# Rescheduling the output-weight hi/lo split across the Scalar, GpSimd and Vector engines, and moving the residual load to the Scalar engine's DMA queue

A Trainium2 kernel in raw Bass, reviewed for correctness before it was run.

## The reference

~~~python
import numpy as np
import jax
import jax.numpy as jnp
def _softmax(x, axis=-1):
    return jax.nn.softmax(x, axis=axis)
def _gelu(x):
    return jax.nn.gelu(x, approximate=True)
def _silu(x):
    return jax.nn.silu(x)
def _sigmoid(x):
    return jax.nn.sigmoid(x)
def _layernorm(x, axis=-1, eps=1e-05):
    m = jnp.mean(x, axis=axis, keepdims=True)
    v = jnp.var(x, axis=axis, keepdims=True)
    return (x - m) / jnp.sqrt(v + eps)
def _scatter_add(tgt, idx, src, axis=0):
    return tgt.at[idx].add(src)
def _segment_sum(src, seg, n):
    return jax.ops.segment_sum(src, seg, n)
kernel_name = 'mk_seq_postln_d1_jaxref_r8_743b20'
def setup_inputs(seed: int=0):
    np.random.seed(seed)
    _w = jnp.asarray
    def _L0_attn_setup():
        import jax, jax.numpy as jnp
        import numpy as np
        B, S, D = (2, 128, 512)
        H, KVH, HD = (32, 8, 128)
        GROUPS = H // KVH
        LAT, LH = (128, 32)
        THETA = 10000.0
        SCALE = 1.0 / float(np.sqrt(HD))
        def _rope_cos_sin(seq_len, head_dim, theta):
            inv_freq = 1.0 / theta ** (jnp.arange(0, head_dim, 2, dtype=jnp.float32) / head_dim)
            t = jnp.arange(seq_len, dtype=jnp.float32)
            freqs = jnp.outer(t, inv_freq)
            emb = jnp.concatenate([freqs, freqs], axis=-1)
            return (jnp.cos(emb), jnp.sin(emb))
        def _rotate_half(x):
            h = x.shape[-1] // 2
            return jnp.concatenate([-x[..., h:], x[..., :h]], axis=-1)
        def _apply_rope(x, cos, sin):
            return x * cos[None, None] + _rotate_half(x) * sin[None, None]
        def _causal_attn(q, k, v, scale):
            s = jnp.einsum('bhqd,bhkd->bhqk', q, k) * scale
            mask = jnp.tril(jnp.ones((q.shape[2], k.shape[2]), dtype=bool))
            s = jnp.where(mask[None, None], s, jnp.finfo(s.dtype).min)
            p = jax.nn.softmax(s, axis=-1)
            return jnp.einsum('bhqk,bhkd->bhqd', p, v)
        key = jax.random.key(seed)
        ks = jax.random.split(key, 9)
        sd = 0.02
        mk = lambda k, shape: jax.random.normal(k, shape, dtype=jnp.float32) * sd
        return {'hidden_states': jax.random.normal(ks[0], (B, S, D), dtype=jnp.float32), 'w_q': mk(ks[1], (D, H * HD)), 'w_k': mk(ks[2], (D, KVH * HD)), 'w_v': mk(ks[3], (D, KVH * HD)), 'w_o': mk(ks[4], (H * HD, D)), 'w_lq': mk(ks[5], (D, LAT)), 'w_lk': mk(ks[6], (LAT, LH * HD)), 'w_lv': mk(ks[7], (D, LH * HD)), 'w_lo': mk(ks[8], (LH * HD, D))}
    _L0_attn_in = _L0_attn_setup()
    def _L0_ffn_setup():
        import jax, jax.numpy as jnp
        import numpy as np
        R = 16
        LORA_ALPHA = 16
        SCALING = LORA_ALPHA / R
        key = jax.random.key(seed)
        kx, kr, ka = jax.random.split(key, 3)
        B, S, D, DO, E = (4, 256, 512, 512, 8)
        x = jax.random.normal(kx, (B, S, D), dtype=jnp.float32)
        bound_r = 1.0 / np.sqrt(D)
        route_w = jax.random.uniform(kr, (E, D), jnp.float32, -bound_r, bound_r)
        bound_a = 1.0 / np.sqrt(D)
        A = jax.random.uniform(ka, (E, R, D), jnp.float32, -bound_a, bound_a)
        kb = jax.random.fold_in(key, 7)
        Bw = jax.random.normal(kb, (E, DO, R), dtype=jnp.float32) * 0.02
        return {'x': x, 'route_w': route_w, 'A': A, 'Bw': Bw}
    _L0_ffn_in = _L0_ffn_setup()
    _d = {'L0_attn_hidden_states': _L0_attn_in['hidden_states'], 'L0_attn_w_q': _L0_attn_in['w_q'], 'L0_attn_w_k': _L0_attn_in['w_k'], 'L0_attn_w_v': _L0_attn_in['w_v'], 'L0_attn_w_o': _L0_attn_in['w_o'], 'L0_attn_w_lq': _L0_attn_in['w_lq'], 'L0_attn_w_lk': _L0_attn_in['w_lk'], 'L0_attn_w_lv': _L0_attn_in['w_lv'], 'L0_attn_w_lo': _L0_attn_in['w_lo'], 'L0_ffn_route_w': _L0_ffn_in['route_w'], 'L0_ffn_A': _L0_ffn_in['A'], 'L0_ffn_Bw': _L0_ffn_in['Bw']}
    _x0 = _d['L0_attn_hidden_states']
    _d['L0_attn_hidden_states'] = jax.random.normal(jax.random.fold_in(jax.random.key(seed), 1), (1, 1024, 512), dtype=_x0.dtype)
    del _x0
    return _d
def reference(L0_attn_hidden_states, L0_attn_w_q, L0_attn_w_k, L0_attn_w_v, L0_attn_w_o, L0_attn_w_lq, L0_attn_w_lk, L0_attn_w_lv, L0_attn_w_lo, L0_ffn_route_w, L0_ffn_A, L0_ffn_Bw):
    def _L0_attn_ref(hidden_states, w_q, w_k, w_v, w_o, w_lq, w_lk, w_lv, w_lo):
        import jax, jax.numpy as jnp
        import numpy as np
        B, S, D = (2, 128, 512)
        H, KVH, HD = (32, 8, 128)
        GROUPS = H // KVH
        LAT, LH = (128, 32)
        THETA = 10000.0
        SCALE = 1.0 / float(np.sqrt(HD))
        def _rope_cos_sin(seq_len, head_dim, theta):
            inv_freq = 1.0 / theta ** (jnp.arange(0, head_dim, 2, dtype=jnp.float32) / head_dim)
            t = jnp.arange(seq_len, dtype=jnp.float32)
            freqs = jnp.outer(t, inv_freq)
            emb = jnp.concatenate([freqs, freqs], axis=-1)
            return (jnp.cos(emb), jnp.sin(emb))
        def _rotate_half(x):
            h = x.shape[-1] // 2
            return jnp.concatenate([-x[..., h:], x[..., :h]], axis=-1)
        def _apply_rope(x, cos, sin):
            return x * cos[None, None] + _rotate_half(x) * sin[None, None]
        def _causal_attn(q, k, v, scale):
            s = jnp.einsum('bhqd,bhkd->bhqk', q, k) * scale
            mask = jnp.tril(jnp.ones((q.shape[2], k.shape[2]), dtype=bool))
            s = jnp.where(mask[None, None], s, jnp.finfo(s.dtype).min)
            p = jax.nn.softmax(s, axis=-1)
            return jnp.einsum('bhqk,bhkd->bhqd', p, v)
        x = hidden_states
        bsz, q_len, _ = x.shape
        q = (x @ w_q).reshape(bsz, q_len, H, HD).transpose(0, 2, 1, 3)
        k = (x @ w_k).reshape(bsz, q_len, KVH, HD).transpose(0, 2, 1, 3)
        v = (x @ w_v).reshape(bsz, q_len, KVH, HD).transpose(0, 2, 1, 3)
        lq = x @ w_lq
        lk = (lq @ w_lk).reshape(bsz, q_len, LH, HD).transpose(0, 2, 1, 3)
        lv = (x @ w_lv).reshape(bsz, q_len, LH, HD).transpose(0, 2, 1, 3)
        cos, sin = _rope_cos_sin(q_len, HD, THETA)
        q = _apply_rope(q, cos, sin)
        k = _apply_rope(k, cos, sin)
        lk = _apply_rope(lk, cos, sin)
        k = jnp.repeat(k, GROUPS, axis=1)
        v = jnp.repeat(v, GROUPS, axis=1)
        attn = _causal_attn(q, k, v, SCALE)
        lat = _causal_attn(q, lk, lv, SCALE)
        attn = attn.transpose(0, 2, 1, 3).reshape(bsz, q_len, H * HD)
        lat = lat.transpose(0, 2, 1, 3).reshape(bsz, q_len, LH * HD)
        return attn @ w_o + lat @ w_lo
    def _L0_ffn_ref(x, route_w, A, Bw):
        import jax, jax.numpy as jnp
        import numpy as np
        R = 16
        LORA_ALPHA = 16
        SCALING = LORA_ALPHA / R
        logits = jnp.einsum('bsd,ed->bse', x, route_w)
        topk_v, topk_idx = jax.lax.top_k(logits, 1)
        E = logits.shape[-1]
        route_weight = jax.nn.one_hot(topk_idx[..., 0], E, dtype=logits.dtype) * topk_v
        h = jnp.einsum('bsd,erd->bser', x, A)
        wh = route_weight[..., None] * h
        out = jnp.einsum('bser,eor->bso', wh, Bw) * SCALING
        return out
    x = L0_attn_hidden_states
    x = _layernorm(x + _L0_attn_ref(x, L0_attn_w_q, L0_attn_w_k, L0_attn_w_v, L0_attn_w_o, L0_attn_w_lq, L0_attn_w_lk, L0_attn_w_lv, L0_attn_w_lo), axis=-1)
    x = _layernorm(x + _L0_ffn_ref(x, L0_ffn_route_w, L0_ffn_A, L0_ffn_Bw), axis=-1)
    return x
_drawn_inputs = setup_inputs
def setup_inputs(seed=0):
    import zlib
    import numpy as np
    out = dict(_drawn_inputs(seed))
    spreads = {}
    factors = {'L0_attn_w_q': 5.613, 'L0_attn_w_k': 5.72, 'L0_attn_w_lq': 8.0, 'L0_attn_w_lk': 8.0}
    for name, (base, spread) in spreads.items():
        noise = np.random.default_rng([zlib.crc32(name.encode()), seed]).standard_normal(out[name].shape)
        drawn = base * np.exp(spread * noise) if base else spread * noise
        out[name] = jnp.asarray(drawn.astype(out[name].dtype))
    for name, factor in factors.items():
        out[name] = (out[name] * factor).astype(out[name].dtype)
    return out
~~~

## The kernel before

This version passed the check below.

Parts that the change does not touch are left out, as marked.

~~~python
from contextlib import ExitStack
import numpy as np
import concourse.bass as bass
from concourse import mybir
P = 128
F32 = mybir.dt.float32
F32R = mybir.dt.float32r
BF16 = mybir.dt.bfloat16
ALU = mybir.AluOpType
ACT = mybir.ActivationFunctionType
AX = mybir.AxisListType
S, D = 1024, 512
H, KVH, HD = 32, 8, 128
E, R = 8, 16
GROUPS = KVH
PAIRS = 2
CT = D // P
ST = S // P
HALF = HD // 2
EPS = 1e-5
MASKED = -1e30
STEPS = 4
TILES = STEPS * ST
CHUNKS = TILES // 2
LONG_BANKS = (0, 1)
SHORT_BANK = 2
T_BANKS = (3, 4, 5)
O_BANKS = (6, 7)
R_LAG = 3
EARLY, MID = 2, 1
EARLY_UNIT = 3
T_LAG = 4
LO_LAG = T_LAG + 1
PV_LONG, PV_SHORT = 1, 3
P_SLOTS = 3
P_COLS = 1152
RAW_SLOTS = 3
RAW_COLS = 1024
SEED = 1
LOADS = ("q0", "kv", "lv0", "oa0", "ob0", "q1", "lv1", "oa1", "ob1")
POOL_LO = ("q0", "k", "v", "lv0", "q1", "lv1")
SPLIT_LAST = {"q0": "q0", "kv": "v", "lv0": "lv0", "q1": "q1", "lv1": "lv1"}
OUT_PARTS = ("oa", "ob")
OUT_AFTER = (9, 11)
UNITS = (
    [("q", 0, 0), ("q", 0, 1), ("lk", 0, 0), ("v", 0), ("lk", 0, 1), ("v", 1), ("q", 1, 0), ("q", 1, 1), ("lk", 1, 0), ("v", 2), ("lk", 1, 1), ("v", 3), ("k", 0, 0), ("k", 0, 1), ("v", 4), ("v", 5), ("v", 6), ("v", 7)],
    [("q", 0, 0), ("q", 0, 1), ("lk", 0, 0), ("v", 0), ("lk", 0, 1), ("v", 1), ("q", 1, 0), ("q", 1, 1), ("lk", 1, 0), ("v", 2), ("lk", 1, 1), ("v", 3), ("v", 4), ("v", 5), ("v", 6), ("v", 7)],
)
ROPE_UNITS = tuple([u for u, x in enumerate(units) if x[0] != "v"] for units in UNITS)
ROPES = tuple(len(x) for x in ROPE_UNITS)
LN_TILES = ST // 2
ORDER = (4, 3, 5, 2, 6, 1, 7, 0)
HEADS_AT_ONCE = ((4, 3), (5, 2), (6, 1), (7, 0))
def tile_of(n):
    if n < 2 * ST:
        return n // ST, 1, ORDER[n % ST]
    return n % 4 // 2, 0, HEADS_AT_ONCE[n // 4 - ST // 2][n % 2]
OUT_ORDER = tuple(i for pair in HEADS_AT_ONCE for i in pair)
HEAD = {34: ((0, 0, 2),), 35: ((1, 0, 2), (2, 0, 2)), 36: ((0, 2, 4), (1, 2, 4))}
BEGUN = {y: last for heads in HEAD.values() for y, _, last in heads}
BANKS = 4
def chunk_after(n):
    return n // 4 * 2 + n % 2
def blocks_of_product(n):
    a, latent, i = tile_of(n)
    return 2 * (i // 2) + 2 if latent else i + 1
PV_BEFORE, PV_AFTER, O_SLOT = {}, {}, {}
for _n in range(2, TILES, 4):
    PV_AFTER[_n + 6] = (_n, 0, blocks_of_product(_n))
    O_SLOT[_n + 7] = _n
for _n in range(3, TILES, 4):
    PV_AFTER[_n + 7] = (_n, 0, blocks_of_product(_n))
    O_SLOT[_n + 8] = _n
SLOTS = max(O_SLOT) + 1
HI_LAG = 3
# ... lines 76 to 88 left out
UNITS_BEFORE = [sum(len(blocks_of(t)) for t in range(n)) for n in range(TILES + 1)]
T_UNITS = UNITS_BEFORE[-1]
def score_banks(n):
    return (SHORT_BANK,) if n % 2 else LONG_BANKS
def block_kernel(nc, xT, x, wlq, wq, wkv, wlk, wlv, wo, cos, sin, route_a, bwT, out):
    with ExitStack() as ctx:
        def sb(name, shape, dt=F32):
            return ctx.enter_context(nc.sbuf_tensor(name, shape, dt))
        def sem(name):
            return ctx.enter_context(nc.semaphore(name))
        ps = ctx.enter_context(nc.psum_tensor("ps", [P, 8, 512], F32))
# ... lines 100 to 108 left out
        probs = sb("probs", [P, P_SLOTS, P_COLS])
        acc = sb("acc", [P, ST, D])
        cos_t, sin_t = sb("cos_t", [P, S]), sb("sin_t", [P, S])
        ident = sb("ident", [P, P])
# ... lines 113 to 127 left out
        def raw_part(name):
            kind = name.rstrip("01")
            src = raw_of("kv" if kind in ("k", "v") else name).rearrange("p (c n) -> p c n", c=CT)
            return {"k": src[:, :, 0:HD], "v": src[:, :, HD:2 * HD]}.get(kind, src)
        q_w, k_w = parts("q"), parts("k")
        wo_w = [w[:, 1:3].rearrange("p a t d -> p (a t d)") for w in (val_hi, val_lo)]
        vals_w = [w[:, 1, 0:3 * CT * HD].rearrange("p (c n) -> p c n", c=CT) for w in (pt_hi, pt_lo)]
        names = """tab_in tab_turned tab_made wlq_in res_in wlk_in ffn_in const_made x_hi_made x_lo_made wlq_hi_made wlq_lo_made
            lq_mm lq_hi_made lq_lo_made w_hi w_lo_pool wo_hi wo_lo wlk_hi_made wlk_lo_made
            rope_mm val_mm val_hi_made val_lo_made
            rope_mul rope_add rope_hi rope_lo
# ... lines 139 to 146 left out
        def rope_base(g, pair, k):
            return g * sum(ROPES) + (pair * ROPES[0] + k)
        def load_landed(eng, g, name):
            i = LOADS.index(name)
            per_slot = len(LOADS) // RAW_SLOTS
            eng.wait_ge(raw_in[i % RAW_SLOTS], g * (16 * per_slot) + 16 * (i // RAW_SLOTS + 1))
        def output_weights(part, pair):
            return [raw_of(f"{OUT_PARTS[part]}{pair}")] + [w[:, 2 * D * part:2 * D * part + 2 * D] for w in wo_w]
        def output_step(step):
            latent, a = 1 - step // 2, step % 2
# ... lines 157 to 166 left out
        def raw_of(name):
            return raw[:, LOADS.index(name) % RAW_SLOTS, :]
        def roped(pair, r):
            kind, a, h = UNITS[pair][ROPE_UNITS[pair][r]]
            return [(k if kind == "k" else ql[:, a if kind == "q" else 2 + a, :])[:, 512 * h:512 * h + 512]
                    for k, ql in ((k_hi, ql_hi), (k_lo, ql_lo))]
        def probs_of(n):
            w, slot = P * (tile_of(n)[2] + 1), n // 2 % P_SLOTS
            return probs[:, slot, P_COLS - w:P_COLS] if n % 2 else probs[:, slot, 0:w]
        def wait_probs_free(eng, g, pair, n):
            before = n - 4 - n % 2
            if before >= 2:
                eng.wait_ge(q["turned"], per_pair(g, pair, T_UNITS, UNITS_BEFORE[before]))
            else:
                eng.wait_ge(q["rope_lo"], rope_base(g, pair, ROPES[pair] - P_SLOTS + n // 2 + 1))
        def scores_of(n):
            banks, w = score_banks(n), P * (tile_of(n)[2] + 1)
            return ps[:, banks[0]:banks[-1] + 1, 0:w // len(banks)]
        block = ctx.enter_context(nc.Block())
        @block.sync
        def _(sp):
            sp.dma_start(probs[:, 0, 0:512], wlq).then_inc(q["wlq_in"], 16)
            for c in range(CT):
                sp.dma_start(acc[:].rearrange("p t n -> p (t n)")[:, S * c:S * c + S], xT[:, S * c:S * c + S]
                             ).then_inc(x_in[c], 16)
            for slot, table in ((1, cos), (2, sin)):
                twice = probs[:, slot, 0:2 * ST * HALF].rearrange("p (t f d) -> p t f d", t=ST, f=2)
                for f in range(2):
                    sp.dma_start(twice[:, :, f, :], table).then_inc(q["tab_in"], 16)
            sp.wait_ge(q["x_lo_made"], CT)
            sp.dma_start(acc[:], x).then_inc(q["res_in"], 16)
            with sp.Fori(0, GROUPS) as g:
                for pair in range(PAIRS):
                    sp.wait_ge(q["wlk_lo_made"], SEED + per_pair(g, pair, 1, 0))
                    sp.dma_start(wlk_raw[:], wlk[g, pair]).then_inc(q["wlk_in"], 16)
                    for i, name in enumerate(LOADS):
                        if (i >= LOADS.index("q1")) != bool(pair):
                            continue
                        before = LOADS[i - RAW_SLOTS]
                        now = int(i >= RAW_SLOTS)
                        if before in SPLIT_LAST:
                            n = POOL_LO.index(SPLIT_LAST[before]) + 1
                            sp.wait_ge(q["w_lo_pool"], SEED + g * len(POOL_LO) + (n if now else 0))
                        else:
                            n = int(before[-1]) * 2 + (1 if before[:2] == "oa" else 2)
                            sp.wait_ge(q["wo_lo"], SEED + g * (PAIRS * 2) + (n if now else 0))
                        kind = name.rstrip("01")
                        src = {"q": lambda: wq[g, pair], "kv": lambda: wkv[g], "lv": lambda: wlv[g, pair],
                               "oa": lambda: wo[g, pair, 0], "ob": lambda: wo[g, pair, 1]}[kind]()
                        sp.dma_start(raw_of(name), src).then_inc(raw_in[i % RAW_SLOTS], 16)
            sp.wait_ge(q["wo_lo"], SEED + GROUPS * PAIRS * len(OUT_PARTS))
            sp.wait_ge(q["w_lo_pool"], SEED + GROUPS * len(POOL_LO))
            sp.dma_start(raw[:, 0, 0:CT * (E + E * R)], route_a).then_inc(q["ffn_in"], 16)
            sp.dma_start(raw[:, 1, 0:D], bwT).then_inc(q["ffn_in"], 16)
            for t in range(ST):
                sp.wait_ge(q["finished"], t + 1)
                sp.dma_start(out[:, t, :], acc[:, t, :]).then_inc(q["stored"], 16)
            sp.wait_ge(q["stored"], 16 * ST)
        @block.tensor
        def _(pe):
# ... lines 227 to 233 left out
            def latent_query():
                pe.wait_ge(q["wlq_lo_made"], 1)
                for c in range(CT):
                    pe.wait_ge(q["x_lo_made"], c + 1)
                    for n in range(2):
                        mm = three(ps[:, 4 + n, :],
# ... lines 240 to 250 left out
            def bank_read(g, pair, u):
                if UNITS[pair][u][0] == "v":
                    pe.wait_ge(q["val_lo_made"], per_pair(g, pair, ST, UNITS[pair][u][1] + 1))
                else:
                    pe.wait_ge(q["rope_mul"], rope_base(g, pair, ROPE_UNITS[pair].index(u) + 1))
            def unit(g, pair, u):
                kind, x = UNITS[pair][u][:2]
# ... lines 258 to 260 left out
                if kind == "v":
                    if x == 0:
                        pe.wait_ge(q["w_lo_pool"], SEED + g * len(POOL_LO) + (POOL_LO.index(f"lv{pair}") + 1))
                    n0 = HD if pair else 0
                    for c in range(CT):
# ... lines 266 to 269 left out
                if kind == "lk":
                    if (x, h) == (0, 0):
                        pe.wait_ge(q["wlk_lo_made"], SEED + per_pair(g, pair, 1, 1))
                    mm = three(ps[:, bank, :], [w[:, HD * x:HD * x + HD] for w in (wlk_hi, wlk_lo)],
                               [w[:, 512 * h:512 * h + 512] for w in (lq_hi, lq_lo)], True, True)
                else:
                    if (x, h) == (0, 0):
                        pe.wait_ge(q["w_lo_pool"], SEED + g * len(POOL_LO) + (POOL_LO.index(f"q{pair}" if kind == "q" else "k") + 1))
                    for c in range(CT):
                        mm = three(ps[:, bank, :], [w[:, c, HD * x:HD * x + HD] for w in (q_w if kind == "q" else k_w)],
                                   [w[:, c, 512 * h:512 * h + 512] for w in (x_hi, x_lo)], c == 0, c == CT - 1)
                mm.then_inc(q["rope_mm"], 1)
            def scores(g, pair, n):
                a, latent, i = tile_of(n)
                if n == 0:
                    pe.wait_ge(q["out_added"], SEED + per_pair(g, pair, ST, 0))
                if n in (0, ST, 2 * ST):
                    made = max(ropes_until(pair, "q", a), ropes_until(pair, "lk", a) if latent else 0,
# ... lines 288 to 329 left out
            def outputs(g, pair, y, step0, step1):
                t = OUT_ORDER[y]
                if step0 == 0:
# ... lines 333 to 336 left out
                    else:
                        pe.wait_ge(q["out_added"], SEED + per_pair(g, pair, ST, y - 3))
                for step in range(step0, step1):
                    if y == 0 and step < 2:
                        pe.wait_ge(q["wo_lo"], SEED + per_pair(g, pair, len(OUT_PARTS), step + 1))
                        pe.wait_ge(q["o_lo_made"], per_pair(g, pair, CHUNKS, ST // 2 * (step + 1)))
                    if step == 2:
# ... lines 344 to 346 left out
                if step1 == STEPS:
                    mm.then_inc(q["out_mm"], 1)
            pe.sem_inc(q["pv_mm"], SEED)
            pe.sem_inc(q["out_mm"], SEED)
            latent_query()
            pe.wait_ge(q["const_made"], 2)
# ... lines 353 to 379 left out
            for t in range(ST + 2):
                if t < ST:
# ... lines 382 to 384 left out
                    for c in range(CT):
                        mm = pe.transpose(ps[:, t % 2, P * c:P * c + P], acc[:, t, P * c:P * c + P], ident[:])
                    mm.then_inc(q["x1_turned"], 1)
                if t >= 2:
                    if t == 2:
                        pe.wait_ge(q["ffn_in"], 32)
                        pe.wait_ge(q["out_added"], SEED + GROUPS * PAIRS * ST)
                    pe.wait_ge(q["x1T_made"], t - 1)
                    for c in range(CT):
                        mm = pe.matmul(ps[:, 4 + (t - 2) // 2, 256 * (t % 2):256 * (t % 2) + E + E * R],
                                       probs[:].rearrange("p b n -> p (b n)")[:, 512 * ((t - 2) % 6) + P * c:512 * ((t - 2) % 6) + P * c + P],
                                       ra[:, c, :], start=c == 0 and t % 2 == 0, stop=c == CT - 1 and t % 2 == 1,
                                       skip_group_check=True)
                    mm.then_inc(q["logits_mm"], 1)
            for t in range(ST + 1):
                if t < ST:
                    pe.wait_ge(q["wh_made"], t + 1)
                    if t >= 2:
                        pe.wait_ge(q["whT_made"], t - 1)
                    pe.transpose(ps[:, t % 2, 0:P], raw[:, 2, P * t:P * t + P], ident[:]).then_inc(q["wh_turned"], 1)
                if t >= 1:
                    pe.wait_ge(q["whT_made"], t)
                    if t >= 3:
                        pe.wait_ge(q["y_added"], t - 2)
                    pe.matmul(ps[:, 2 + (t - 1) % 2, :], probs[:, 0, P * ((t - 1) % 2):P * ((t - 1) % 2) + P],
                              raw[:, 1, 0:D], start=True, stop=True).then_inc(q["y_mm"], 1)
        @block.scalar
        def _(act):
            def hi(dst, src):
                return nc.scalar.activation(dst, src, ACT.Copy)
            def weights_hi(g, name):
                load_landed(act, g, "kv" if name in ("k", "v") else name)
                hi(parts(name)[0], raw_part(name)).then_inc(q["w_hi"], 1)
            def output_hi(g, pair, n):
                m = chunk_after(n)
                act.wait_ge(q["pv_mm"], SEED + per_pair(g, pair, CHUNKS, m + 1))
                hi(output_part(n)[0], product_of(n)).then_inc(q["o_hi_made"], 1)
                if m in OUT_AFTER:
                    part = OUT_AFTER.index(m)
                    load_landed(act, g, f"{OUT_PARTS[part]}{pair}")
                    src, h, _ = output_weights(part, pair)
                    hi(h, src).then_inc(q["wo_hi"], 1)
            def probs_hi(g, pair, n):
                half, first, q0 = part_of_pt(n)
                dst = pt_hi[:, half, :].rearrange("p (j n) -> p j n", j=ST)
                for x, (b0, b1) in enumerate(blocks_of(n)):
                    u = UNITS_BEFORE[n] + x
                    act.wait_ge(q["turned"], per_pair(g, pair, T_UNITS, u + 1))
                    hi(dst[:, first + b0:first + b1, q0:q0 + P],
                       ps[:, T_BANKS[u % len(T_BANKS)], 0:P * (b1 - b0)].rearrange("p (j n) -> p j n", n=P)
                       ).then_inc(q["pt_hi_made"], 1)
            def exponentials(g, pair, n):
                act.wait_ge(q["maxed"], per_pair(g, pair, TILES, n + 1))
                dst = probs_of(n)
                nc.scalar.activation(dst, dst, ACT.Exp, bias=neg_max[:, n % 8:n % 8 + 1], scale=-1.0,
                                     accum_out=row_sum[:, n % 8:n % 8 + 1]).then_inc(q["exped"], 1)
            def rope_hi(g, pair, r):
                act.wait_ge(q["rope_add"], rope_base(g, pair, r + 1))
                hi(roped(pair, r)[0], probs[:, slot_of_rope(pair, r), 0:512]).then_inc(q["rope_hi"], 1)
            xraw = acc[:].rearrange("p t n -> p (t n)").rearrange("p (c n) -> p c n", c=CT)
            act.wait_ge(q["wlq_in"], 16)
            hi(pt_hi[:, 0, 0:512], probs[:, 0, 0:512]).then_inc(q["wlq_hi_made"], 1)
            for c in range(CT):
                act.wait_ge(x_in[c], 16)
                hi(x_hi[:, c, :], xraw[:, c, :]).then_inc(q["x_hi_made"], 1)
            for n in range(2):
                act.wait_ge(q["lq_mm"], n + 1)
                hi(lq_hi[:, 512 * n:512 * n + 512], ps[:, 4 + n, :]).then_inc(q["lq_hi_made"], 1)
            with act.Fori(0, GROUPS) as g:
                for pair in range(PAIRS):
                    act.wait_ge(q["pv_mm"], SEED + per_pair(g, pair, CHUNKS, 0))
                    act.wait_ge(q["wlk_in"], g * 32 + 16 * (pair + 1))
                    weights_hi(g, f"q{pair}")
                    hi(wlk_hi[:], wlk_raw[:]).then_inc(q["wlk_hi_made"], 1)
                    if pair == 0:
                        weights_hi(g, "k")
                    if pair == 0:
                        weights_hi(g, "v")
                    weights_hi(g, f"lv{pair}")
                    for u in range(len(UNITS[pair])):
                        if u == len(UNITS[pair]) - EARLY_UNIT:
                            for n in range(EARLY):
                                exponentials(g, pair, n)
                        for r in hi_at(pair, u):
                            rope_hi(g, pair, r)
                        if UNITS[pair][u][0] == "v":
                            t, v0 = UNITS[pair][u][1], pair
                            act.wait_ge(q["val_mm"], per_pair(g, pair, ST, t + 1))
                            hi(val_hi[:, v0:3, t, :], ps[:, 4 + u % BANKS, HD * v0:3 * HD].rearrange("p (a d) -> p a d", d=HD)
                               ).then_inc(q["val_hi_made"], 1)
                    for k in range(SLOTS):
                        if k in O_SLOT:
                            output_hi(g, pair, O_SLOT[k])
                        if 0 <= k - T_LAG < TILES:
                            probs_hi(g, pair, k - T_LAG)
                        if EARLY <= k < TILES:
                            exponentials(g, pair, k)
            def roots(signal, made):
                for half in range(2):
                    ts = slice(LN_TILES * half, LN_TILES * (half + 1))
                    act.wait_ge(q[signal], half + 1)
                    nc.scalar.activation(root[:, ts], ve[:, ts], ACT.Sqrt).then_inc(q[made], 1)
            roots("ve_made", "root_made")
            for t in range(ST):
                act.wait_ge(q["x1_turned"], t + 1)
                if t >= 6:
                    act.wait_ge(q["logits_mm"], t - 5)
                nc.scalar.activation(probs[:].rearrange("p b n -> p (b n)")[:, 512 * (t % 6):512 * (t % 6) + 512],
                                     ps[:, t % 2, :], ACT.Copy).then_inc(q["x1T_made"], 1)
            act.wait_ge(q["logits_mm"], ST)
            for t in range(ST):
                act.wait_ge(q["wh_turned"], t + 1)
                if t >= 2:
                    act.wait_ge(q["y_mm"], t - 1)
                nc.scalar.activation(probs[:, 0, P * (t % 2):P * (t % 2) + P], ps[:, t % 2, 0:P],
                                     ACT.Copy).then_inc(q["whT_made"], 1)
            roots("ve2_made", "root2_made")
        @block.gpsimd
        def _(pool):
            pool.sem_inc(q["w_lo_pool"], SEED)
            pool.sem_inc(q["wlk_lo_made"], SEED)
            chain = [0]
            def link(ins):
                chain[0] += 1
                ins.then_inc(q["const_made"], 1)
                pool.wait_ge(q["const_made"], chain[0])
            link(nc.gpsimd.memset(ident[:], 0.0))
            link(nc.gpsimd.affine_select(out=ident[:], in_=ident[:], compare_op=ALU.not_equal, fill=1.0, base=0,
                                         pattern=[[-1, P]], channel_multiplier=1))
            link(nc.gpsimd.memset(mask[:], 0.0))
            nc.gpsimd.affine_select(out=mask[:, S - P:S], in_=mask[:, S - P:S], compare_op=ALU.is_ge, fill=MASKED,
                                    base=0, pattern=[[-1, P]], channel_multiplier=1).then_inc(q["mask_made"], 1)
            link(nc.gpsimd.iota(order[:], pattern=[[-1, E]], base=E, channel_multiplier=0,
                                allow_small_or_imprecise_dtypes=True))
            def weights_lo(g, name):
                pool.wait_ge(q["w_hi"], g * len(POOL_LO) + (POOL_LO.index(name) + 1))
                h, l = parts(name)
                nc.gpsimd.tensor_tensor(l, raw_part(name), h, ALU.subtract).then_inc(q["w_lo_pool"], 1)
            with pool.Fori(0, GROUPS) as g:
                for pair in range(PAIRS):
                    weights_lo(g, f"q{pair}")
                    pool.wait_ge(q["wlk_hi_made"], per_pair(g, pair, 1, 1))
                    nc.gpsimd.tensor_tensor(wlk_lo[:], wlk_raw[:], wlk_hi[:], ALU.subtract).then_inc(q["wlk_lo_made"], 1)
                    if pair == 0:
                        weights_lo(g, "k")
                        weights_lo(g, "v")
                    weights_lo(g, f"lv{pair}")
                    for r in range(ROPES[pair] + 1):
                        if r < ROPES[pair]:
                            b = probs[:, slot_of_rope(pair, r), :]
                            pool.wait_ge(q["rope_mul"], rope_base(g, pair, r + 1))
                            nc.gpsimd.tensor_tensor(b[:, 0:512], b[:, 0:512], b[:, 512:1024], ALU.add).then_inc(q["rope_add"], 1)
                        if r >= 1:
                            pool.wait_ge(q["rope_hi"], rope_base(g, pair, r))
                            h, l = roped(pair, r - 1)
                            nc.gpsimd.tensor_tensor(l, probs[:, slot_of_rope(pair, r - 1), 0:512], h, ALU.subtract
                                                    ).then_inc(q["rope_lo"], 1)
                    for k in range(TILES):
                        b = probs_of(k)
                        pool.wait_ge(q["inverted"], per_pair(g, pair, TILES, k + 1))
                        nc.gpsimd.tensor_tensor(b, b, inv_sum[:, k % 8:k % 8 + 1].to_broadcast([P, b.shape[-1]]),
                                                ALU.mult).then_inc(q["normed"], 1)
        @block.vector
        def _(dve):
            def lo(dst, src, h):
                return nc.vector.tensor_tensor(dst, src, h, ALU.subtract)
            dve.sem_inc(q["wo_lo"], SEED)
            dve.sem_inc(q["out_added"], SEED)
            xraw = acc[:].rearrange("p t n -> p (t n)").rearrange("p (c n) -> p c n", c=CT)
            dve.wait_ge(q["wlq_hi_made"], 1)
            lo(pt_lo[:, 0, 0:512], probs[:, 0, 0:512], pt_hi[:, 0, 0:512]).then_inc(q["wlq_lo_made"], 1)
            for c in range(CT):
                dve.wait_ge(q["x_hi_made"], c + 1)
                lo(x_lo[:, c, :], xraw[:, c, :], x_hi[:, c, :]).then_inc(q["x_lo_made"], 1)
            for n in range(2):
                dve.wait_ge(q["lq_hi_made"], n + 1)
                lo(lq_lo[:, 512 * n:512 * n + 512], ps[:, 4 + n, :], lq_hi[:, 512 * n:512 * n + 512]
                   ).then_inc(q["lq_lo_made"], 1)
            for y in range(4):
                dve.wait_ge(q["tab_turned"], y + 1)
                cols = slice(512 * (y % 2), 512 * (y % 2) + 512)
                if y < 2:
                    nc.vector.tensor_copy(cos_t[:, cols], ps[:, y, :]).then_inc(q["tab_made"], 1)
                else:
                    nc.vector.tensor_copy(sin_t[0:HALF, cols], ps[0:HALF, y, :]).then_inc(q["tab_made"], 1)
                    nc.vector.tensor_scalar(sin_t[HALF:P, cols], ps[HALF:P, y, :], -1.0, None, ALU.mult).then_inc(q["tab_made"], 1)
            dve.wait_ge(q["tab_made"], 6)
            dve.wait_ge(q["res_in"], 16)
            dve.wait_ge(q["mask_made"], 1)
            def rope(g, pair, r):
                u = ROPE_UNITS[pair][r]
                dve.wait_ge(q["rope_mm"], rope_base(g, pair, r + 1))
                if r >= P_SLOTS:
                    dve.wait_ge(q["rope_lo"], rope_base(g, pair, r - P_SLOTS + 1))
                src, b = ps[:, 4 + u % BANKS, :], probs[:, slot_of_rope(pair, r), :]
                cols = slice(512 * UNITS[pair][u][2], 512 * UNITS[pair][u][2] + 512)
                nc.vector.tensor_tensor(b[:, 0:512], src, cos_t[:, cols], ALU.mult)
                nc.vector.tensor_tensor(b[0:HALF, 512:1024], src[HALF:P], sin_t[HALF:P, cols], ALU.mult)
                nc.vector.tensor_tensor(b[HALF:P, 512:1024], src[0:HALF], sin_t[0:HALF, cols], ALU.mult
                                        ).then_inc(q["rope_mul"], 1)
            def values_lo(g, pair, u):
                t, v0 = UNITS[pair][u][1], pair
                dve.wait_ge(q["val_hi_made"], per_pair(g, pair, ST, t + 1))
                lo(val_lo[:, v0:3, t, :], ps[:, 4 + u % BANKS, HD * v0:3 * HD].rearrange("p (a d) -> p a d", d=HD),
                   val_hi[:, v0:3, t, :]).then_inc(q["val_lo_made"], 1)
            def probs_lo(g, pair, n):
                half, first, q0 = part_of_pt(n)
                h, l = (w[:, half, :].rearrange("p (j n) -> p j n", j=ST) for w in (pt_hi, pt_lo))
                for x, (b0, b1) in enumerate(blocks_of(n)):
                    u = UNITS_BEFORE[n] + x
                    dve.wait_ge(q["pt_hi_made"], per_pair(g, pair, T_UNITS, u + 1))
                    lo(l[:, first + b0:first + b1, q0:q0 + P],
                       ps[:, T_BANKS[u % len(T_BANKS)], 0:P * (b1 - b0)].rearrange("p (j n) -> p j n", n=P),
                       h[:, first + b0:first + b1, q0:q0 + P]).then_inc(q["pt_lo_made"], 1)
            def row_max(g, pair, n):
                dve.wait_ge(q["scored"], per_pair(g, pair, TILES, n + 1))
                wait_probs_free(dve, g, pair, n)
                w, b = P * (tile_of(n)[2] + 1), len(score_banks(n))
                dve.sem_inc(q["scores_seen"], 1)
                nc.vector.tensor_tensor_reduce(
                    out=probs_of(n).rearrange("p (b n) -> p b n", b=b), in0=scores_of(n),
                    in1=mask[:, S - w:S].rearrange("p (b n) -> p b n", b=b), scale=-1.0, scalar=-MASKED,
                    op0=ALU.add, op1=ALU.min, accum_out=neg_max[:, n % 8:n % 8 + 1]).then_inc(q["maxed"], 1)
            def inverse(g, pair, n):
                dve.wait_ge(q["exped"], per_pair(g, pair, TILES, n + 1))
                nc.vector.reciprocal(inv_sum[:, n % 8:n % 8 + 1], row_sum[:, n % 8:n % 8 + 1]
                                     ).then_inc(q["inverted"], 1)
            def output_lo(g, pair, n):
                m = chunk_after(n)
                h, l = output_part(n)
                dve.wait_ge(q["o_hi_made"], per_pair(g, pair, CHUNKS, m + 1))
                lo(l, product_of(n), h).then_inc(q["o_lo_made"], 1)
                if m in OUT_AFTER:
                    part = OUT_AFTER.index(m)
                    src, h, l = output_weights(part, pair)
                    dve.wait_ge(q["wo_hi"], per_pair(g, pair, len(OUT_PARTS), part + 1))
                    lo(l, src, h).then_inc(q["wo_lo"], 1)
            with dve.Fori(0, GROUPS) as g:
                for pair in range(PAIRS):
                    last = len(UNITS[pair]) - 1
                    for u in range(last + 1):
                        if u >= 1 and UNITS[pair][u - 1][0] == "v":
                            values_lo(g, pair, u - 1)
                        if UNITS[pair][u][0] != "v":
                            rope(g, pair, ROPE_UNITS[pair].index(u))
                        if u == len(UNITS[pair]) - EARLY_UNIT:
                            for n in range(EARLY):
                                row_max(g, pair, n)
                        if u == last:
                            for n in range(EARLY):
                                inverse(g, pair, n)
                            for n in range(EARLY, EARLY + MID):
                                row_max(g, pair, n)
                    values_lo(g, pair, last)
                    for k in range(SLOTS):
                        if 0 <= k - LO_LAG < TILES:
                            probs_lo(g, pair, k - LO_LAG)
                        if EARLY + MID <= k < TILES:
                            row_max(g, pair, k)
                        if EARLY <= k - 1 < TILES:
                            inverse(g, pair, k - 1)
                        if k in O_SLOT:
                            output_lo(g, pair, O_SLOT[k])
                    for y, t in enumerate(OUT_ORDER):
                        dve.wait_ge(q["out_mm"], SEED + per_pair(g, pair, ST, y + 1))
                        nc.vector.tensor_tensor(acc[:, t, :], ps[:, y % 4, :], acc[:, t, :], ALU.add
                                                ).then_inc(q["out_added"], 1)
            def link(name, count, ins):
                count[0] += 1
                ins.then_inc(q[name], 1)
                dve.wait_ge(q[name], count[0])
            def moments(name, count, half):
                for aggregate in (False, True):
                    for t in range(LN_TILES * half, LN_TILES * (half + 1)):
                        (nc.vector.bn_aggr(stats[:, t, 6:8], stats[:, t, 0:6]) if aggregate else
                         nc.vector.bn_stats(stats[:, t, 0:6], acc[:, t, :])).then_inc(q[name], 1)
                    count[0] += LN_TILES
                    dve.wait_ge(q[name], count[0])
            def var_eps(half, signal):
                ts = slice(LN_TILES * half, LN_TILES * (half + 1))
                nc.vector.tensor_scalar(ve[:, ts], stats[:, ts, 7], EPS, None, ALU.add).then_inc(q[signal], 1)
            def inverse_root(name, count, half, signal):
                ts = slice(LN_TILES * half, LN_TILES * (half + 1))
                dve.wait_ge(q[signal], half + 1)
                link(name, count, nc.vector.reciprocal(rstd[:, ts], root[:, ts]))
                link(name, count, nc.vector.tensor_tensor(newton[:, ts], rstd[:, ts], rstd[:, ts], ALU.mult))
                link(name, count, nc.vector.tensor_tensor(newton[:, ts], newton[:, ts], ve[:, ts], ALU.mult))
                link(name, count, nc.vector.tensor_scalar(newton[:, ts], newton[:, ts], -0.5, 1.5, ALU.mult, ALU.add))
                link(name, count, nc.vector.tensor_tensor(rstd[:, ts], rstd[:, ts], newton[:, ts], ALU.mult))
            def finish(count, half):
                inverse_root("ln2_chain", count, half, "root2_made")
                for t in range(LN_TILES * half, LN_TILES * (half + 1)):
                    normalize(t).then_inc(q["finished"], 1)
            def normalize(t):
                return nc.vector.tensor_scalar(acc[:, t, :], acc[:, t, :], stats[:, t, 6:7], rstd[:, t:t + 1],
                                               ALU.subtract, ALU.mult)
            dve.wait_ge(q["out_added"], SEED + GROUPS * PAIRS * ST)
            ln = [0]
            for half in range(2):
# ... lines 684 to 689 left out
            def step(ins):
                chain[0] += 1
                ins.then_inc(q["route_chain"], 1)
                dve.wait_ge(q["route_chain"], chain[0])
            chain = [0]
            dve.wait_ge(q["logits_mm"], ST)
            mix = ps[:, 4:8, :].rearrange("p b (y n) -> p (b y) n", y=2)
            logits, equal, ranked, first, weight = (route[:, i] for i in range(5))
# ... lines 698 to 709 left out
            for half in range(2):
                for t in range(LN_TILES * half, LN_TILES * (half + 1)):
                    dve.wait_ge(q["y_mm"], t + 1)
                    nc.vector.tensor_tensor(acc[:, t, :], ps[:, 2 + t % 2, :], acc[:, t, :], ALU.add
                                            ).then_inc(q["y_added"], 1)
                dve.wait_ge(q["y_added"], LN_TILES * (half + 1))
                moments("ln2_chain", ln2, half)
                var_eps(half, "ve2_made")
# ... lines 718 to 726 left out
def kernel(**inputs):
# ... lines 728 to 753 left out
    args = [nc.dram_tensor(k, v.shape, F32, kind="ExternalInput").ap() for k, v in arrays.items()]
    out = nc.dram_tensor("out", (S, D), F32, kind="ExternalOutput").ap()
# ... lines 756 to 759 left out
~~~

## The change

The change takes the residual split of the output weights off the busy Vector engine and gives it to GpSimd. The rounded half moves to an earlier slot on the Scalar engine, as soon as the latent values that share its storage have been consumed. The residual `x` is loaded from the Scalar engine's queue, so the sync engine can prefetch the first group's weights without waiting for the input split. The Vector engine now waits for the residual only when it first adds into `acc`.

~~~diff
--- before.py
+++ after.py
@@ -40,9 +40,10 @@
 LOADS = ("q0", "kv", "lv0", "oa0", "ob0", "q1", "lv1", "oa1", "ob1")
 POOL_LO = ("q0", "k", "v", "lv0", "q1", "lv1")
 SPLIT_LAST = {"q0": "q0", "kv": "v", "lv0": "lv0", "q1": "q1", "lv1": "lv1"}
 OUT_PARTS = ("oa", "ob")
-OUT_AFTER = (9, 11)
+OUT_HI_SLOT = (16, 24)
+OUT_LO_TILE = (17, 25)
 UNITS = (
     [("q", 0, 0), ("q", 0, 1), ("lk", 0, 0), ("v", 0), ("lk", 0, 1), ("v", 1), ("q", 1, 0), ("q", 1, 1), ("lk", 1, 0), ("v", 2), ("lk", 1, 1), ("v", 3), ("k", 0, 0), ("k", 0, 1), ("v", 4), ("v", 5), ("v", 6), ("v", 7)],
     [("q", 0, 0), ("q", 0, 1), ("lk", 0, 0), ("v", 0), ("lk", 0, 1), ("v", 1), ("q", 1, 0), ("q", 1, 1), ("lk", 1, 0), ("v", 2), ("lk", 1, 1), ("v", 3), ("v", 4), ("v", 5), ("v", 6), ("v", 7)],
 )
@@ -192,10 +193,8 @@
             for slot, table in ((1, cos), (2, sin)):
                 twice = probs[:, slot, 0:2 * ST * HALF].rearrange("p (t f d) -> p t f d", t=ST, f=2)
                 for f in range(2):
                     sp.dma_start(twice[:, :, f, :], table).then_inc(q["tab_in"], 16)
-            sp.wait_ge(q["x_lo_made"], CT)
-            sp.dma_start(acc[:], x).then_inc(q["res_in"], 16)
             with sp.Fori(0, GROUPS) as g:
                 for pair in range(PAIRS):
                     sp.wait_ge(q["wlk_lo_made"], SEED + per_pair(g, pair, 1, 0))
                     sp.dma_start(wlk_raw[:], wlk[g, pair]).then_inc(q["wlk_in"], 16)
@@ -418,13 +417,12 @@
             def output_hi(g, pair, n):
                 m = chunk_after(n)
                 act.wait_ge(q["pv_mm"], SEED + per_pair(g, pair, CHUNKS, m + 1))
                 hi(output_part(n)[0], product_of(n)).then_inc(q["o_hi_made"], 1)
-                if m in OUT_AFTER:
-                    part = OUT_AFTER.index(m)
-                    load_landed(act, g, f"{OUT_PARTS[part]}{pair}")
-                    src, h, _ = output_weights(part, pair)
-                    hi(h, src).then_inc(q["wo_hi"], 1)
+            def output_weights_hi(g, pair, part):
+                load_landed(act, g, f"{OUT_PARTS[part]}{pair}")
+                src, h, _ = output_weights(part, pair)
+                hi(h, src).then_inc(q["wo_hi"], 1)
             def probs_hi(g, pair, n):
                 half, first, q0 = part_of_pt(n)
                 dst = pt_hi[:, half, :].rearrange("p (j n) -> p j n", j=ST)
                 for x, (b0, b1) in enumerate(blocks_of(n)):
@@ -449,8 +447,10 @@
                 hi(x_hi[:, c, :], xraw[:, c, :]).then_inc(q["x_hi_made"], 1)
             for n in range(2):
                 act.wait_ge(q["lq_mm"], n + 1)
                 hi(lq_hi[:, 512 * n:512 * n + 512], ps[:, 4 + n, :]).then_inc(q["lq_hi_made"], 1)
+            act.wait_ge(q["x_lo_made"], CT)
+            nc.scalar.dma_start(acc[:], x).then_inc(q["res_in"], 16)
             with act.Fori(0, GROUPS) as g:
                 for pair in range(PAIRS):
                     act.wait_ge(q["pv_mm"], SEED + per_pair(g, pair, CHUNKS, 0))
                     act.wait_ge(q["wlk_in"], g * 32 + 16 * (pair + 1))
@@ -478,8 +478,10 @@
                         if 0 <= k - T_LAG < TILES:
                             probs_hi(g, pair, k - T_LAG)
                         if EARLY <= k < TILES:
                             exponentials(g, pair, k)
+                        if k in OUT_HI_SLOT:
+                            output_weights_hi(g, pair, OUT_HI_SLOT.index(k))
             def roots(signal, made):
                 for half in range(2):
                     ts = slice(LN_TILES * half, LN_TILES * (half + 1))
                     act.wait_ge(q[signal], half + 1)
@@ -502,8 +504,9 @@
         @block.gpsimd
         def _(pool):
             pool.sem_inc(q["w_lo_pool"], SEED)
             pool.sem_inc(q["wlk_lo_made"], SEED)
+            pool.sem_inc(q["wo_lo"], SEED)
             chain = [0]
             def link(ins):
                 chain[0] += 1
                 ins.then_inc(q["const_made"], 1)
@@ -543,13 +546,17 @@
                         b = probs_of(k)
                         pool.wait_ge(q["inverted"], per_pair(g, pair, TILES, k + 1))
                         nc.gpsimd.tensor_tensor(b, b, inv_sum[:, k % 8:k % 8 + 1].to_broadcast([P, b.shape[-1]]),
                                                 ALU.mult).then_inc(q["normed"], 1)
+                        if k in OUT_LO_TILE:
+                            part = OUT_LO_TILE.index(k)
+                            src, h, l = output_weights(part, pair)
+                            pool.wait_ge(q["wo_hi"], per_pair(g, pair, len(OUT_PARTS), part + 1))
+                            nc.gpsimd.tensor_tensor(l, src, h, ALU.subtract).then_inc(q["wo_lo"], 1)
         @block.vector
         def _(dve):
             def lo(dst, src, h):
                 return nc.vector.tensor_tensor(dst, src, h, ALU.subtract)
-            dve.sem_inc(q["wo_lo"], SEED)
             dve.sem_inc(q["out_added"], SEED)
             xraw = acc[:].rearrange("p t n -> p (t n)").rearrange("p (c n) -> p c n", c=CT)
             dve.wait_ge(q["wlq_hi_made"], 1)
             lo(pt_lo[:, 0, 0:512], probs[:, 0, 0:512], pt_hi[:, 0, 0:512]).then_inc(q["wlq_lo_made"], 1)
@@ -568,9 +575,8 @@
                 else:
                     nc.vector.tensor_copy(sin_t[0:HALF, cols], ps[0:HALF, y, :]).then_inc(q["tab_made"], 1)
                     nc.vector.tensor_scalar(sin_t[HALF:P, cols], ps[HALF:P, y, :], -1.0, None, ALU.mult).then_inc(q["tab_made"], 1)
             dve.wait_ge(q["tab_made"], 6)
-            dve.wait_ge(q["res_in"], 16)
             dve.wait_ge(q["mask_made"], 1)
             def rope(g, pair, r):
                 u = ROPE_UNITS[pair][r]
                 dve.wait_ge(q["rope_mm"], rope_base(g, pair, r + 1))
@@ -613,13 +619,8 @@
                 m = chunk_after(n)
                 h, l = output_part(n)
                 dve.wait_ge(q["o_hi_made"], per_pair(g, pair, CHUNKS, m + 1))
                 lo(l, product_of(n), h).then_inc(q["o_lo_made"], 1)
-                if m in OUT_AFTER:
-                    part = OUT_AFTER.index(m)
-                    src, h, l = output_weights(part, pair)
-                    dve.wait_ge(q["wo_hi"], per_pair(g, pair, len(OUT_PARTS), part + 1))
-                    lo(l, src, h).then_inc(q["wo_lo"], 1)
             with dve.Fori(0, GROUPS) as g:
                 for pair in range(PAIRS):
                     last = len(UNITS[pair]) - 1
                     for u in range(last + 1):
@@ -645,8 +646,10 @@
                             inverse(g, pair, k - 1)
                         if k in O_SLOT:
                             output_lo(g, pair, O_SLOT[k])
                     for y, t in enumerate(OUT_ORDER):
+                        if y == 0:
+                            dve.wait_ge(q["res_in"], 16)
                         dve.wait_ge(q["out_mm"], SEED + per_pair(g, pair, ST, y + 1))
                         nc.vector.tensor_tensor(acc[:, t, :], ps[:, y % 4, :], acc[:, t, :], ALU.add
                                                 ).then_inc(q["out_added"], 1)
             def link(name, count, ins):
~~~

## The check

The check is the build for the chip, then a run in the instruction-level simulator with its race detector on. The run must end, and the outputs must be finite and agree with the reference within bounds. The ways it can end:

A. it passes
B. a data race: two accesses to the same memory (SBUF, PSUM or DRAM) that nothing orders, a PSUM bank conflict among them
C. a semaphore race: a wait that different increments can meet, or an increment or clear that is not ordered with a wait and can change what the wait sees
D. deadlock or hang: instructions wait on each other for ever, whether the build finds the cycle, the simulator stops, or the run times out
E. NaN or inf turns up in an output or on the way
F. wrong values: finite, but they differ from the reference by more than the check allows
G. a read of memory that was never written or still holds another tile's data, or an access out of bounds
H. the build refuses the kernel: no space, an operand or instruction that the hardware rules do not allow, or a check of the builder such as low-precision accumulation
I. the chip stops the program with an error

## The review, before the run

**`val_hi`/`val_lo` overlay (greatest risk).** `wo_w` maps output weights onto `val[:, 1:3]`, so part 0 (columns 0:1024) replaces `val[:, 1]` and part 1 replaces `val[:, 2]`. These hold the latent values of heads a=0 and a=1.
- `tile_of` puts latent a=0 in tiles 0–7, and `chunk_after` maps these to chunks 0–3. Latent a=1 is chunks 4–7.
- `O_SLOT` gives n=7 slot 15 and n=15 slot 23. In slot 15 the Scalar engine waits for `pv_mm` at SEED + 4, and in slot 23 at SEED + 8.
- The new splits run at the ends of slots 16 and 24, so each comes after the last product that reads its plane. Products still running read the other latent plane or `val[:, 0]`.
- The exact value index in the products is in omitted lines. The projection order (`HD * v0:3 * HD` into `val[:, v0:3]`) supports this reading.

**GpSimd write of `val_lo`.** It waits for `wo_hi`, which follows the `pv_mm` wait, so PE's reads of that plane are finished. The Vector engine's earlier `values_lo` writes are ordered through `val_lo_made`, PE and `pv_mm`. In the next pair the Vector engine rewrites `val_lo` only after `val_hi_made`. That follows `val_mm`, which PE issues after the outputs that waited for `wo_lo`. The same path protects GpSimd's read of `val_hi`.

**Counts.** `wo_hi` rises by two per pair with no seed, and GpSimd waits for `per_pair(..., part + 1)`. `wo_lo` rises by SEED plus two per pair. Both the seed and the increments moved to GpSimd, so there is a single incrementing engine. The waits in SP and PE keep their values, with the final SP target at SEED + 32.

**Deadlock.** At k=17 GpSimd has already waited for `inverted` of tile 17. That needs `exped(17)`, which the Scalar engine issues in slot 17, after the slot 16 split. The `wo_hi` wait is therefore already met, and k=25 against slot 24 is the same. The `oa`/`ob` loads need only earlier `w_lo_pool` counts or the previous pair's `wo_lo`, so no cycle appears.

**`raw` reuse.** SP overwrites an `oa`/`ob` slot after `wo_lo`, which follows both the Scalar read and the GpSimd read. The final `wh` write to `raw[:, 2]` follows `out_mm`, which follows PE's `wo_lo` wait.

**Lost side effects.** The old `wo_lo` part 1 came from Vector slot 31, after `row_max(31)`. It therefore also told PE that the score banks had been read.
- Step 0 of y=0 never had that cover, because it waited only for part 0, from slot 27.
- With `T_LAG` 4, tile 30 is turned in slot 34 and tile 31 in slot 35. Each needs `normed`, hence `maxed`. `HEAD` writes bank 0 in slot 34 and bank 2 in slot 35, the same slots, so these two turns alone do not show the order without the old signal.
- This is the place that deserves the least trust, because the waits at the start of `outputs` are omitted.

**Residual load.** The Scalar engine waits for all `x_in`, then for `x_lo_made` at CT, before overwriting `acc`. Its own reads are covered through `x_hi_made` and the Vector engine. The only early consumer is the `out_added` addition, which now follows `dve.wait_ge(q["res_in"], 16)`. One DMA raises that semaphore once, so repeating the wait in later trips is harmless. The Trainium skill's "DMA: Bandwidth & Descriptors" allows plain DMAs from the ACT queue. No local in the scalar function shadows `x`.

**SP running ahead.** Early loads go to `raw` and `wlk_raw`. The visible preamble uses `probs`, `acc` and `pt_*`, not these.

**Operands and numerics.** The GpSimd subtract has the same form as `weights_lo`, with SBUF operands only and 1024 columns on each side. The values are unchanged and there is no new uninitialised read. The `inv_sum` ring of eight is still held back by `wait_probs_free`.

Chances: A 92%, B 3%, C 1%, D 1%, E 0.5%, F 1%, G 0.5%, H 0.8%, I 0.2%.

Forecast: A.

## The result

The version passed the check. It also gave the right result on a Trainium2 chip.

## Which parts matter

Each of these was run through the same check:

- the change without its part at lines 453 to 482 (from `with act.Fori(0, GROUPS) as g:`) of the kernel before: deadlocked ("DeadlockException: Deadlock detected! / simulate(): machine quiescent with 8 timeline(s) still parked — deadlock: /   core 0 I-133: parked on SemWait { wait: SyncWait { sync_type: semaphore, id: 118, ant_name: Some("wo_lo"), wait_mode: sem_ge_reg, wait_value: None, wait_reg: Some("SP_tmp_130") }, receive_overhead_ns: 0 }")
- the change without its part at lines 506 to 547 (from `chain = [0]`) of the kernel before: deadlocked ("DeadlockException: Deadlock detected! / simulate(): machine quiescent with 34 timeline(s) still parked — deadlock: /   core 0 I-270: parked on DeviceAcquire { device: Engine { engine: PE, component: WAIT_STAGE }, role: OTHER, parts: DeviceParts { mask: 65535, mode: 0 } }")

## Why

**Where the rounded weights land.** `wo_w` views `val_hi` and `val_lo` at `w[:, 1:3]`. Each part is `2 * D` = 1024 columns, and one plane is ST × HD = 1024. Part 0 therefore replaces plane 1 and part 1 replaces plane 2.

Latent head a=0 is tiles 0 to 7, chunks 0 to 3. `O_SLOT` puts n=7 in slot 15, where `act.wait_ge(q["pv_mm"], SEED + per_pair(g, pair, CHUNKS, m + 1))` asks for four chunks. n=15 falls in slot 23 and asks for eight. `OUT_HI_SLOT = (16, 24)` puts each split after its own wait in Scalar order.

Had the first slot been 14, the last wait passed would be that of n=6, three chunks. Chunk 3 could still be reading plane 1: a race (not run).

**The GpSimd half.** It waits for `wo_hi`, so it inherits the `pv_mm` ordering. Its operands `src`, `h` and `l` are all in SBUF, which matters because GpSimd has no access to PSUM (Trainium skill, "PSUM — Partial Sum Buffer").

**No cycle.** By tile 17 GpSimd has waited for `inverted` of tile 17, hence for `exped` of tile 17. The Scalar engine issues that in slot 17, after the split of slot 16. Tile 25 against slot 24 is alike.

A wait placed at tile 11 would close a cycle. Before its split in slot 16 the Scalar engine runs `probs_hi` of tile 12, which needs `normed` of tile 12, later in GpSimd order (not run).

**Counts.** `wo_lo` gets its seed and all 32 increments (8 groups × 2 pairs × 2 parts) from GpSimd, matching SP's last wait at `SEED + GROUPS * PAIRS * len(OUT_PARTS)`.

**The runs with a part left out.**
- Without the Scalar insertions, nothing calls `output_weights_hi`. GpSimd's increment of `wo_lo` stands after its wait for `wo_hi` at tile 17 of the first pair, so it never comes. SP has passed the `kv` and `lv0` waits, which need only the seed. Its next `wo_lo` wait is before the `lv1` load, at SEED + 1. The tool names SP parked on `wo_lo`, which agrees.
- Without the GpSimd insertions, the seed is gone too. SP issues the `q0` load, then waits for `wo_lo` at SEED before `kv`, and nothing increments it. The tool line printed names only PE's wait stage, so this placement is read from the code.

**The residual.** `act.wait_ge(q["x_lo_made"], CT)` stands before the DMA overwrites `acc`. Vector makes `x_lo` only after `x_hi_made`, so both readers have finished. The first use of the residual is the add, after `dve.wait_ge(q["res_in"], 16)`. One DMA raises that semaphore to 16 for good, so repeating the wait is harmless. Dropping it would let the add race the load (not run).

**Lost ordering.** The old second `wo_lo` increment came from Vector slot 31 (chunk 11, n=23), after `row_max` of tile 31. The new one comes from GpSimd tile 25 and says nothing of the last score reads. By the constants, with `T_LAG` 4, tile 30 is turned in slot 34 and tile 31 in slot 35, the same slots in which `HEAD` writes bank 0 and bank 2, so the turns alone do not show the order.

**Not settled.** PE's calls that use `T_LAG` and `HEAD`, and the first waits in `outputs`, are left out, so which line guards the score banks is not shown. The value index in the products is left out too, so the match of latent head to plane is inferred from the projection order. The first run removed the residual DMA together with the split. By the count above it stalls before Vector reaches `res_in`, so it does not test the residual move alone. No run tried other slots.

## On a chip

The result states that this version also gave the right result on a Trainium2 chip, but a right result there does not by itself show that every access is ordered under other timings. GpSimd and Vector instructions with two SBUF inputs contend for a shared read port, and the loser blocks rather than reading wrong data (Trainium skill, "SBUF — State Buffer"). Whether the change is faster is not shown.

## The review in hindsight

The forecast was right. The deciding step was to place each new split against the last product that reads its plane: "in slot 15 the Scalar engine waits for `pv_mm` at SEED + 4, and in slot 23 at SEED + 8". The second was to compare GpSimd's tile with the Scalar slot through `exped`, which showed before any run that the `wo_hi` wait cannot close a cycle.

The review also asked what the old `wo_lo` increment had ordered by its position, and found the lost cover over the score banks. It named this as the least trusted place because the waits in `outputs` are omitted, which was fair.

One statement is firmer than the printed code allows: "which PE issues after the outputs that waited for `wo_lo`". The PE group loop is among the lines left out. The `HEAD` table supports the statement by putting steps 0 and 1 of y=0, the two that wait for `wo_lo`, in slot 34, and the pass reports nothing against it.

## What to carry to other kernels

When a producer moves to another engine, move its seed and every increment with it. The run without the GpSimd insertions, which removed both, deadlocked. Check that the signal it waits for is still issued: the run without the Scalar insertions stalled with SP on `wo_lo`, two signals downstream of the missing call. Then list what the old increment also ordered by its place in program order, and find another wait for each. GpSimd can take over such work only when no operand is in PSUM.
